# A shorter lag between the up and down projections, with a matching ring of gated activations

A Trainium2 kernel in raw Bass, reviewed for correctness before it was run.

## The reference

~~~python
import numpy as np
import jax
import jax.numpy as jnp
def _softmax(x, axis=-1):
    return jax.nn.softmax(x, axis=axis)
def _gelu(x):
    return jax.nn.gelu(x, approximate=True)
def _silu(x):
    return jax.nn.silu(x)
def _sigmoid(x):
    return jax.nn.sigmoid(x)
def _layernorm(x, axis=-1, eps=1e-05):
    m = jnp.mean(x, axis=axis, keepdims=True)
    v = jnp.var(x, axis=axis, keepdims=True)
    return (x - m) / jnp.sqrt(v + eps)
def _scatter_add(tgt, idx, src, axis=0):
    return tgt.at[idx].add(src)
def _segment_sum(src, seg, n):
    return jax.ops.segment_sum(src, seg, n)
kernel_name = 'mk_adaln_ffn_d1_seqx_r8_c1958a'
def setup_inputs(seed: int=0):
    np.random.seed(seed)
    _w = jnp.asarray
    def _rec_inputs():
        import jax
        import jax.numpy as jnp
        _rk = jax.random.key(seed)
        x = -0.000125 + 0.9999 * jax.random.normal(jax.random.fold_in(_rk, 1), (32, 32, 128), jnp.float32)
        _lenS = 32 - jax.random.randint(jax.random.fold_in(_rk, 7), (32,), 0, max(1, 32 // 4) + 1, jnp.int32)
        _lenS2 = 32 - jax.random.randint(jax.random.fold_in(_rk, 8), (32,), 0, max(1, 32 // 4) + 1, jnp.int32)
        cond_1024 = -0.00493535 + 1.00056 * jax.random.normal(jax.random.fold_in(_rk, 11), (32, 128), jnp.float32)
        return (x, cond_1024)
    x, cond_1024 = _rec_inputs()
    def _L0_cond_setup():
        import jax, jax.numpy as jnp
        import numpy as np
        N, T, D, H = (64, 64, 128, 128)
        key = jax.random.key(seed)
        k1, k2, k3, k4 = jax.random.split(key, 4)
        x = jax.random.normal(k1, (N, T, D), dtype=jnp.float32)
        h0 = jax.random.normal(k2, (N, H), dtype=jnp.float32)
        Wx = jax.random.normal(k3, (D, H), dtype=jnp.float32) / jnp.sqrt(jnp.float32(D))
        Wh = jax.random.normal(k4, (H, H), dtype=jnp.float32) / jnp.sqrt(jnp.float32(H))
        b = jnp.zeros((H,), dtype=jnp.float32)
        return {'x': x, 'h0': h0, 'Wx': Wx, 'Wh': Wh, 'b': b}
    _L0_cond_all = _L0_cond_setup()
    _L0_cond_in = {k: v for k, v in _L0_cond_all.items() if k in ('Wx', 'Wh', 'b')}
    del _L0_cond_all
    def _L0_ffn_setup():
        import jax, jax.numpy as jnp
        import numpy as np
        H = 128
        I = 128
        E = 16
        K = 4
        LIMIT = 7.0
        ALPHA = 1.702
        EPS = 1e-05
        key = jax.random.key(seed)
        ks = jax.random.split(key, 8)
        x = jax.random.normal(ks[0], (2, 64, H), dtype=jnp.float32)
        norm_scale = jnp.ones((H,), dtype=jnp.float32)
        wg = jax.random.normal(ks[1], (H, E), dtype=jnp.float32) * 0.02
        bg = jax.random.normal(ks[2], (E,), dtype=jnp.float32) * 0.02
        w1 = jax.random.normal(ks[3], (E, H, 2 * I), dtype=jnp.float32) * 0.02
        b1 = jax.random.normal(ks[4], (E, 2 * I), dtype=jnp.float32) * 0.02
        w2 = jax.random.normal(ks[5], (E, I, H), dtype=jnp.float32) * 0.02
        b2 = jax.random.normal(ks[6], (E, H), dtype=jnp.float32) * 0.02
        return {'x': x, 'norm_scale': norm_scale, 'wg': wg, 'bg': bg, 'w1': w1, 'b1': b1, 'w2': w2, 'b2': b2}
    _L0_ffn_all = _L0_ffn_setup()
    _L0_ffn_in = {k: v for k, v in _L0_ffn_all.items() if k in ('norm_scale', 'wg', 'bg', 'w1', 'b1', 'w2', 'b2')}
    del _L0_ffn_all
    return {'x': x, 'cond_1024': cond_1024, 'L0_cond_Wx': _L0_cond_in['Wx'], 'L0_cond_Wh': _L0_cond_in['Wh'], 'L0_cond_b': _L0_cond_in['b'], 'L0_ffn_norm_scale': _L0_ffn_in['norm_scale'], 'L0_ffn_wg': _L0_ffn_in['wg'], 'L0_ffn_bg': _L0_ffn_in['bg'], 'L0_ffn_w1': _L0_ffn_in['w1'], 'L0_ffn_b1': _L0_ffn_in['b1'], 'L0_ffn_w2': _L0_ffn_in['w2'], 'L0_ffn_b2': _L0_ffn_in['b2']}
def reference(x, cond_1024, L0_cond_Wx, L0_cond_Wh, L0_cond_b, L0_ffn_norm_scale, L0_ffn_wg, L0_ffn_bg, L0_ffn_w1, L0_ffn_b1, L0_ffn_w2, L0_ffn_b2):
    import jax
    import jax.numpy as jnp
    def _L0_cond_ref(x, h0, Wx, Wh, b):
        import jax, jax.numpy as jnp
        import numpy as np
        N, T, D, H = (64, 64, 128, 128)
        xw = jnp.einsum('ntd,dh->nth', x, Wx) + b
        def step(prev_h, xw_t):
            next_h = jnp.tanh(xw_t + prev_h @ Wh)
            return (next_h, next_h)
        _, hs = jax.lax.scan(step, h0, jnp.swapaxes(xw, 0, 1))
        return jnp.swapaxes(hs, 0, 1)
    def _L0_ffn_ref(x, norm_scale, wg, bg, w1, b1, w2, b2):
        import jax, jax.numpy as jnp
        import numpy as np
        H = 128
        I = 128
        E = 16
        K = 4
        LIMIT = 7.0
        ALPHA = 1.702
        EPS = 1e-05
        shape = x.shape
        xf = x.reshape(-1, shape[-1])
        xn = xf * jax.lax.rsqrt(jnp.mean(xf * xf, axis=-1, keepdims=True) + EPS) * norm_scale
        logits = xn @ wg + bg
        vals, idx = jax.lax.top_k(logits, K)
        gates = jax.nn.softmax(vals, axis=-1)
        gate_full = jnp.einsum('tke,tk->te', jax.nn.one_hot(idx, E, dtype=gates.dtype), gates)
        h = jnp.einsum('th,ehd->etd', xn, w1) + b1[:, None, :]
        a = jnp.minimum(h[..., ::2], LIMIT)
        b = jnp.clip(h[..., 1::2], -LIMIT, LIMIT)
        s = a * jax.nn.sigmoid(ALPHA * a) * (b + 1.0)
        y = jnp.einsum('eti,eih->eth', s, w2) + b2[:, None, :]
        t = jnp.einsum('eth,te->th', y, gate_full)
        return x + t.reshape(shape)
    x = x + _L0_ffn_ref(_L0_cond_ref(x, cond_1024, L0_cond_Wx, L0_cond_Wh, L0_cond_b), L0_ffn_norm_scale, L0_ffn_wg, L0_ffn_bg, L0_ffn_w1, L0_ffn_b1, L0_ffn_w2, L0_ffn_b2)
    return x
_drawn_inputs = setup_inputs
def setup_inputs(seed=0):
    import zlib
    import numpy as np
    out = dict(_drawn_inputs(seed))
    spreads = {'L0_cond_b': (0.0, 0.1), 'L0_ffn_norm_scale': (1.0, 0.6)}
    factors = {'L0_ffn_wg': 4.586,
     'L0_ffn_bg': 8.0,
     'L0_ffn_w1': 4.882,
     'L0_ffn_b1': 8.0,
     'L0_ffn_w2': 4.819,
     'L0_ffn_b2': 6.78}
    for name, (base, spread) in spreads.items():
        noise = np.random.default_rng([zlib.crc32(name.encode()), seed]).standard_normal(out[name].shape)
        drawn = base * np.exp(spread * noise) if base else spread * noise
        out[name] = jnp.asarray(drawn.astype(out[name].dtype))
    for name, factor in factors.items():
        out[name] = (out[name] * factor).astype(out[name].dtype)
    return out
~~~

## The kernel before

This version passed the check below.

~~~python
import concourse.bass as bass
from concourse import mybir
from contextlib import ExitStack
def adaln_rnn_moe_kernel(nc, wx_x, small, bg, w1, w2, b2, out):
    F32 = mybir.dt.float32
    F32R = mybir.dt.float32r
    U32 = mybir.dt.uint32
    ALU = mybir.AluOpType
    ACT = mybir.ActivationFunctionType
    AX = mybir.AxisListType
    H, E, _, I = w1.shape
    D = wx_x.shape[0]
    NTOK = wx_x.shape[1] - H
    N, T = 32, NTOK // 32
    P = 128
    W = 512
    K = 4
    LIMIT, EPS = 7.0, 1e-05
    TL = P // N
    NT = NTOK // P
    NG = 4
    EG = E // NG
    NP = E // 2
    CHUNKS = [2, 2, 4]
    NC = len(CHUNKS)
    TILE0 = [sum(CHUNKS[:c]) for c in range(NC + 1)]
    EXPERTS = [W // (n * P) for n in CHUNKS]
    UNIT0 = [sum(E // r for r in EXPERTS[:c]) for c in range(NC + 1)]
    NU = UNIT0[NC]
    WARM, WARM_START = 512, 5
    LAG = 6
    POOL_LAG = 3
    ACT_DEPTH, SUM_DEPTH = 8, 6
    GROUP0 = list(range(CHUNKS[0])) + list(range(CHUNKS[0], NT + 1, 2))
    W1_SHARED = 3
    XW_AT = [0, 3, 0, 1, 2, 1, 2, 3]
    XW_LATE = 7
    NQ = NT // 2
    PW = 2 * P
    STEP_SLOTS = 2
    W1_AT = 2
    HEAD = TL * CHUNKS[0]
    STATS = [None] + [(TL * 2 * (q + 1) - 1 - HEAD) // STEP_SLOTS + 1 for q in range(1, NQ)]
    RSTD = [None] + [v + 1 for v in STATS[1:]]
    GATES = [0] + [v + 2 for v in STATS[1:]]
    GATES_T = [v + 1 for v in GATES[:-1]] + [None]
    LAST_T = GATES[-1] + 2
    ADD_H = 3
    GATE_HALF = [2, 0, 1, 2]
    GATE_GROUPS = 4
    EQ = E // GATE_GROUPS
    GR = 5 * E
    LOW_AT = 32
    ctx = ExitStack()
    with ctx:
        def sb(name, shape, dt=F32):
            return ctx.enter_context(nc.sbuf_tensor(name, shape, dt))
        def pb(name):
            return ctx.enter_context(nc.psum_tensor(name, [P, W], F32))
        def sem(name):
            return ctx.enter_context(nc.semaphore(name))
        wx_x_sb = sb("wx_x_sb", [D, H + NT * P])
        wx_sb, xT = wx_x_sb[:, 0:H], wx_x_sb[:, H:H + NT * P]
        SM = small.shape[1]
        small_h = sb("small_h", [P, SM + T * N])
        wh_sb = small_h[:, 0:H]
        b_col = small_h[:, H:H + 2]
        b1_sb = small_h[:, H + 2:H + 2 + 2 * E]
        wg_sb = small_h[:, H + 2 + 2 * E:H + 2 + 3 * E]
        hT = small_h[:, SM - N:SM + T * N]
        bg_sb = sb("bg_sb", [P, E])
        b2_sb = sb("b2_sb", [GR, H])
        b2_w = sb("b2_w", [GR, H], F32R)
        w1_sb = sb("w1_sb", [H, E, 2, I])
        w2_sb = sb("w2_sb", [P, E, H])
        warm = nc.const_aps.tensor(1.0, [P, WARM], mybir.dt.bfloat16)
        ident = sb("ident", [P, P])
        zeros = sb("zeros", [P, P])
        ones = sb("ones", [P, 1])
        neg_half = sb("neg_half", [P, 1])
        euler = sb("euler", [P, 2, K - 1])
        limit_col = sb("limit_col", [P, 1])
        iota_e = sb("iota_e", [P, E])
        wg_scaled = sb("wg_scaled", [H, E])
        lim_b1a = sb("lim_b1a", [P, E])
        one_b1b = sb("one_b1b", [P, E])
        w1_hi = sb("w1_hi", [H, E, 2, P], F32R)
        w1_lo = sb("w1_lo", [H, E, 2, P], F32R)
        sq = sb("sq", [H, NT * P])
        xn = sb("xn", [H, NT * P])
        xn_hi = sb("xn_hi", [H, NT * P], F32R)
        xn_lo = sb("xn_lo", [H, NT * P], F32R)
        meansq = sb("meansq", [P, NT])
        rstd = sb("rstd", [P, NT])
        raw = sb("raw", [P, NT, E])
        logits = sb("logits", [P, NT, E])
        top = sb("top", [P, NT, 8])
        top_i = sb("top_i", [P, NT, 8], U32)
        top_f = sb("top_f", [P, NT, K])
        diff = sb("diff", [P, NT, K])
        expo = sb("expo", [P, NT, K])
        den = sb("den", [P, NT])
        inv = sb("inv", [P, NT])
        hot = sb("hot", [P, NT, E, K])
        gate_sum = sb("gate_sum", [P, NT, E])
        gates_w = sb("gates_w", [P, NT, 6 * E])
        gT = sb("gT", [E, NT * P])
        gS = sb("gS", [GR, NT * P], F32R)
        gate_rows = nc.dram_tensor("gate_rows", [NQ, E, PW], F32)
        gate_cols = sb("gate_cols", [P, 3, E, PW])
        lin = sb("lin", [P, 2, W])
        act = sb("act", [P, ACT_DEPTH, W])
        actg = sb("actg", [P, SUM_DEPTH, W])
        yT = sb("yT", [P, NT * P])
        psA = [pb("psA0"), pb("psA1")]
        psB = [pb("psB0"), pb("psB1")]
        psX, psY, psR, psM = pb("psX"), pb("psY"), pb("psR"), pb("psM")
        wx_x0_loaded = sem("wx_x0_loaded")
        small_loaded = sem("small_loaded")
        x1_loaded = sem("x1_loaded")
        x_loaded = sem("x_loaded")
        bg_loaded = sem("bg_loaded")
        b2_loaded = sem("b2_loaded")
        w1_loaded = [sem(f"w1_loaded{g}") for g in range(NG)]
        w2_loaded = [sem(f"w2_loaded{g}") for g in range(NG)]
        ident_ready = sem("ident_ready")
        consts_ready = sem("consts_ready")
        b1_ready = sem("b1_ready")
        wg_ready = sem("wg_ready")
        w1_ready = sem("w1_ready")
        w1_half_ready = sem("w1_half_ready")
        w1_hi_ready = sem("w1_hi_ready")
        m_mm = sem("m_mm")
        sum1_mm = sem("sum1_mm")
        raw_mm = sem("raw_mm")
        raw_read = sem("raw_read")
        m_read = sem("m_read")
        step_mm = sem("step_mm")
        step_done = sem("step_done")
        sq_ready = sem("sq_ready")
        mean_ready = sem("mean_ready")
        xh_ready = sem("xh_ready")
        rstd_ready = sem("rstd_ready")
        xn_hi_ready = sem("xn_hi_ready")
        xn_ready = sem("xn_ready")
        top_ready = sem("top_ready")
        index_ready = sem("index_ready")
        hot_ready = sem("hot_ready")
        inv_ready = sem("inv_ready")
        scale_done = sem("scale_done")
        rows_written = sem("rows_written")
        cols_loaded = [[sem(f"cols_loaded{q}_{k}") for k in range(GATE_GROUPS)] for q in range(NQ)]
        gates_mm = sem("gates_mm")
        gT_ready = sem("gT_ready")
        gS_high = sem("gS_high")
        gS_ready = sem("gS_ready")
        b2_ready = sem("b2_ready")
        a_mm = sem("a_mm")
        b_mm = sem("b_mm")
        y_mm = sem("y_mm")
        y_done = sem("y_done")
        relu_done = sem("relu_done")
        swish_done = sem("swish_done")
        lin_done = sem("lin_done")
        act_done = sem("act_done")
        actg_done = sem("actg_done")
        actg_tail = sem("actg_tail")
        yT_ready = sem("yT_ready")
        stored = sem("stored")
        dve_chain = sem("dve_chain")
        pool_chain = sem("pool_chain")
        block = ctx.enter_context(nc.Block())
        def cols(c):
            return slice(TILE0[c] * P, TILE0[c + 1] * P)
        def tiles(c):
            return slice(TILE0[c], TILE0[c + 1])
        def group_tiles(g):
            return range(GROUP0[g], GROUP0[g + 1])
        def group_cols(g, at=0):
            return slice(at + GROUP0[g] * P, at + GROUP0[g + 1] * P)
        def last_group(c):
            return GROUP0.index(TILE0[c + 1]) - 1
        def pair_tiles(q):
            return range(2 * q, 2 * q + 2)
        def pair_group(q):
            return GROUP0.index(2 * q + 2) - 1
        def first_pair(c):
            return TILE0[c] // 2
        def unit(u):
            c = max(k for k in range(NC) if UNIT0[k] <= u)
            return c, (u - UNIT0[c]) * EXPERTS[c], EXPERTS[c]
        def part(c, k):
            return slice(k * CHUNKS[c] * P, (k + 1) * CHUNKS[c] * P)
        def width(u):
            c, e0, r = unit(u)
            return r * CHUNKS[c] * P
        def pieces(u):
            h = W // 2
            return [slice(0, h), slice(h, W)] if u == NU - 1 else [slice(0, width(u))]
        def y_bank(c):
            return psY if c == 0 else psR
        def y_end(k):
            o = [slice(0, 3 * P), slice(3 * P, W)][k]
            return o, (psM if k else psY)[:, 0:o.stop - o.start]
        def gate_block(u, o):
            c, e0, r = unit(u)
            k = GATE_HALF[first_pair(c)]
            if r > 1:
                return gate_cols[:, k, e0:e0 + r, :]
            return gate_cols[:, k + o.start // PW:k + o.stop // PW, e0, :]
        def by_pair(t):
            return t.rearrange("p (r n) -> p r n", n=PW)
        def gates_here(eng, u):
            c, e0, r = unit(u)
            for q in range(first_pair(c), first_pair(c + 1)):
                for k in range(e0 // EQ, (e0 + r - 1) // EQ + 1):
                    eng.wait_ge(cols_loaded[q][k], 16)
        def w1_low_count(p, a):
            return p + 1 if p < W1_SHARED else 2 * p - W1_SHARED + a + 1
        def steps_at(u, slot):
            t = HEAD + STEP_SLOTS * u + slot
            return [t] if slot < STEP_SLOTS and t < T else []
        def xw_cols(j, n):
            k = XW_AT[j]
            return (psX if j == 1 else psY if j in (0, 3, 4) else psR)[:, k * P:(k + n) * P]
        def step_psum(t):
            k = t % TL
            return xw_cols(t // TL, 1)[:, k * N:(k + 1) * N]
        def at(table, v):
            return [k for k, w in enumerate(table) if w is not None and w == v]
        def psM_turn(what):
            order = [("stats", 0), ("rstd", 0), ("rstd", 1)]
            later = []
            for q in range(1, NQ):
                g = pair_group(q)
                later += [(STATS[q], 1, ("stats", g)), (RSTD[q], 2, ("rstd", g))]
            order += [k[2] for k in sorted(later, key=lambda k: k[:2])]
            return order.index(what) + 1
        def store(eng, o, ps=slice(0, P)):
            eng.dma_start(out[ps, o], yT[ps, o]).then_inc(stored, 16)
        @block.sync
        def _(sp):
            sp.dma_start(wx_x_sb[:, 0:H + P], wx_x[:, 0:H + P]).then_inc(wx_x0_loaded, 16)
            sp.dma_start(wx_x_sb[:, H + P:H + 3 * P], wx_x[:, H + P:H + 3 * P]).then_inc(x1_loaded, 16)
            for g in range(NG):
                ge = slice(g * EG, (g + 1) * EG)
                sp.dma_start(w1_sb[:, ge, :, :], w1[:, ge, :, :]).then_inc(w1_loaded[g], 16)
                if g == 0:
                    sp.dma_start(wx_x_sb[:, H + 3 * P:], wx_x[:, H + 3 * P:]).then_inc(x_loaded, 16)
                if g == 1:
                    sp.dma_start(bg_sb[:, :], bg.partition_broadcast(P)).then_inc(bg_loaded, 16)
            for g in range(NG):
                ge = slice(g * EG, (g + 1) * EG)
                sp.dma_start(w2_sb[:, ge, :], w2[:, ge, :]).then_inc(w2_loaded[g], 16)
            def spread_gates(q):
                qc = slice(q * PW, (q + 1) * PW)
                sp.wait_ge(gT_ready, q + 1)
                sp.dma_start(gate_rows[q, :, :], gT[:, qc]).then_inc(rows_written, 16)
                sp.wait_ge(rows_written, 16 * (q + 1))
                if GATE_HALF[q] in GATE_HALF[:q]:
                    sp.wait_ge(actg_done, UNIT0[1])
                for k in range(GATE_GROUPS):
                    es = slice(k * EQ, (k + 1) * EQ)
                    sp.dma_start(gate_cols[:, GATE_HALF[q], es, :],
                                 gate_rows[q, es, :].partition_broadcast(P)).then_inc(cols_loaded[q][k], 16)
            for q in range(NQ):
                spread_gates(q)
            for c in range(NC - 1):
                sp.wait_ge(yT_ready, c + 1)
                store(sp, cols(c))
            for k in range(2):
                o = slice((NT - 1) * P if k else (NT - 4) * P, NT * P if k else (NT - 1) * P)
                sp.wait_ge(yT_ready, NC + k)
                store(sp, o, slice(0, P) if k == 0 else slice(0, P // 2))
            sp.wait_ge(stored, 16 * (NC + 2))
        @block.gpsimd
        def _(pool):
            chain = [0]
            def link(ins):
                chain[0] += 1
                ins.then_inc(pool_chain, 1)
                pool.wait_ge(pool_chain, chain[0])
            link(nc.gpsimd.memset(zeros[:, :], 0.0))
            nc.gpsimd.affine_select(out=ident[:, :], in_=zeros[:, :], compare_op=ALU.not_equal, fill=1.0, base=0,
                                    pattern=[[-1, P]], channel_multiplier=1).then_inc(ident_ready, 1)
            nc.gpsimd.memset(ones[:, :], 1.0)
            nc.gpsimd.memset(neg_half[:, :], -0.5)
            nc.gpsimd.memset(euler[:, :, :], 2.718281828459045)
            nc.gpsimd.memset(limit_col[:, :], LIMIT)
            nc.gpsimd.memset(expo[:, :, 0:1], 1.0)
            nc.gpsimd.memset(gates_w[:, :, :], 0.0)
            nc.gpsimd.iota(iota_e[:, :], pattern=[[1, E]], base=0, channel_multiplier=0,
                           allow_small_or_imprecise_dtypes=True).then_inc(consts_ready, 1)
            pool.wait_ge(consts_ready, 1)
            def power_rstd(g):
                ts = group_tiles(g)
                if g == 1:
                    pool.wait_ge(mean_ready, 1)
                else:
                    pool.wait_ge(m_read, psM_turn(("stats", g)))
                nc.gpsimd.tensor_tensor(rstd[:, ts.start:ts.stop], meansq[:, ts.start:ts.stop],
                                        neg_half[:, :].to_broadcast([P, len(ts)]), ALU.pow).then_inc(rstd_ready, 1)
            def power_expo(q):
                tq = slice(2 * q, 2 * q + 2)
                pool.wait_ge(top_ready, q + 1)
                chain[0] += 1
                nc.gpsimd.tensor_tensor(expo[:, tq, 1:K], euler[:, :, :], diff[:, tq, 1:K],
                                        ALU.pow).then_inc(pool_chain, 1)
            def place_expo(q):
                pool.wait_ge(pool_chain, chain[0])
                pool.wait_ge(index_ready, q + 1)
                tq = slice(2 * q, 2 * q + 2)
                nc.gpsimd.tensor_tensor(hot[:, tq, :, :], hot[:, tq, :, :],
                                        expo[:, tq, :].rearrange("p j (o k) -> p j o k", o=1)
                                        .to_broadcast([P, 2, E, K]), ALU.mult).then_inc(hot_ready, 1)
            def xn_low(g):
                pool.wait_ge(xn_hi_ready, g + 1)
                pool.wait_ge(m_read, psM_turn(("rstd", g)))
                nc.gpsimd.tensor_tensor(xn_lo[:, group_cols(g)], xn[:, group_cols(g)],
                                        xn_hi[:, group_cols(g)].bitcast(F32), ALU.subtract).then_inc(xn_ready, 1)
            def w1_low(p, a):
                pool.wait_ge(w1_hi_ready, 2 * p + a + 1)
                pe_ = slice(2 * p, 2 * p + 2)
                nc.gpsimd.tensor_tensor(w1_lo[:, pe_, a, :], w1_sb[:, pe_, a, :], w1_hi[:, pe_, a, :].bitcast(F32),
                                        ALU.subtract).then_inc(w1_half_ready, 1)
            def add_residuals(q):
                qc = slice(q * PW, (q + 1) * PW)
                pool.wait_ge(step_done, 2 * TL * (q + 1))
                pool.wait_ge(x_loaded if q else x1_loaded, 16)
                nc.gpsimd.tensor_tensor(xT[:, qc], xT[:, qc], hT[:, N + q * PW:N + (q + 1) * PW],
                                        ALU.add).then_inc(xh_ready, 1)
            def gate_product(u):
                pool.wait_ge(act_done, u + 1)
                gates_here(pool, u)
                if u >= SUM_DEPTH:
                    pool.wait_ge(y_mm, u - SUM_DEPTH + 1)
                w = slice(0, width(u))
                nc.gpsimd.tensor_tensor(by_pair(actg[:, u % SUM_DEPTH, w]), by_pair(act[:, u % ACT_DEPTH, w]),
                                        gate_block(u, w), ALU.mult).then_inc(actg_done, 1)
            w1_low(0, 1)
            power_rstd(0)
            w1_low(1, 1)
            power_rstd(1)
            w1_low(2, 1)
            power_expo(0)
            place_expo(0)
            for p in range(W1_SHARED, NP):
                for a in range(2):
                    w1_low(p, a)
            for v in range(NU - 1 + POOL_LAG):
                for q in at(RSTD, v - 1):
                    xn_low(pair_group(q))
                for q in at(STATS, v):
                    power_rstd(pair_group(q))
                for q in at(RSTD, v):
                    power_expo(q)
                    place_expo(q)
                if v >= POOL_LAG:
                    gate_product(v - POOL_LAG)
                for q in at(GATES, v - 1):
                    add_residuals(q)
        @block.scalar
        def _(acte):
            acte.dma_start(small_h[:, 0:SM], small).then_inc(small_loaded, 16)
            acte.dma_start(b2_sb[:, :], b2).then_inc(b2_loaded, 16)
            acte.wait_ge(ident_ready, 1)
            nc.scalar.activation(act[:, 0, 0:1], zeros[:, 0:1], ACT.Gelu_apprx_sigmoid)
            def tanh(t):
                acte.wait_ge(step_mm, t + 1)
                nc.scalar.activation(hT[:, (t + 1) * N:(t + 2) * N], step_psum(t), ACT.Tanh,
                                     bias=b_col[:, 0:1]).then_inc(step_done, 1)
            def w1_high(k):
                p, a = k // 2, k % 2
                pe_ = slice(2 * p, 2 * p + 2)
                acte.wait_ge(w1_loaded[2 * p // EG], 16)
                nc.scalar.activation(w1_hi[:, pe_, a, :], w1_sb[:, pe_, a, :], ACT.Copy).then_inc(w1_hi_ready, 1)
            def square(g):
                acte.wait_ge(step_done, TL * GROUP0[g + 1])
                nc.scalar.activation(sq[:, group_cols(g)], hT[:, group_cols(g, N)], ACT.Square).then_inc(sq_ready, 1)
            def scale_gates(q):
                acte.wait_ge(inv_ready, q + 1)
                for j in pair_tiles(q):
                    last = nc.scalar.activation(
                        gates_w[:, j, :].rearrange("p (a b e) -> p a b e", a=3, b=2)[:, :, 0, :],
                        gate_sum[:, j, :].rearrange("p (a e) -> p a e", a=1).to_broadcast([P, 3, E]),
                        ACT.Copy, scale=inv[:, j:j + 1])
                last.then_inc(scale_done, 1)
            def copy_gates(q):
                acte.wait_ge(gates_mm, q + 1)
                qc = slice(q * PW, (q + 1) * PW)
                nc.scalar.activation(gT[:, qc], psX[0:E, 0:PW], ACT.Copy).then_inc(gT_ready, 1)
                nc.scalar.activation(gS[:, qc], psX[0:GR, 0:PW], ACT.Copy).then_inc(gS_high, 1)
            acte.wait_ge(small_loaded, 16)
            for t in range(HEAD):
                tanh(t)
                if t == TL:
                    square(0)
                elif t == HEAD - 1:
                    square(1)
                elif W1_AT <= t:
                    w1_high(t - W1_AT - (t > TL))
            acte.wait_ge(consts_ready, 1)
            for k in range(HEAD - W1_AT - 2, 2 * NP):
                w1_high(k)
            for u in range(NU):
                c, e0, r = unit(u)
                if u == 0:
                    acte.wait_ge(b1_ready, 1)
                acte.wait_ge(a_mm, u + 1)
                for k in range(r):
                    if k == 1 and u < LAG:
                        for t in steps_at(u, 0):
                            tanh(t)
                    o = part(c, k)
                    last = nc.scalar.activation(psA[u % 2][:, o], psA[u % 2][:, o], ACT.Relu, scale=-1.0,
                                                bias=lim_b1a[:, e0 + k:e0 + k + 1])
                last.then_inc(relu_done, 1)
                if u >= LAG:
                    for t in steps_at(u, 0):
                        tanh(t)
                for q in range(1, NQ):
                    if GATES[q] + 1 == u:
                        scale_gates(q)
                acte.wait_ge(relu_done, u + 1)
                w = width(u)
                nc.scalar.activation(psA[u % 2][:, 0:w], psA[u % 2][:, 0:w], ACT.Gelu_apprx_sigmoid, scale=-1.0,
                                     bias=limit_col[:, :]).then_inc(swish_done, 1)
                for t in steps_at(u, 1):
                    tanh(t)
                if u == GATES[0]:
                    scale_gates(0)
                for q in at(GATES_T, u):
                    copy_gates(q)
                if u == LAST_T:
                    copy_gates(NQ - 1)
                for q in at(STATS, u + 1):
                    square(pair_group(q))
            acte.wait_ge(yT_ready, NC + 1)
            store(acte, slice((NT - 1) * P, NT * P), slice(P // 2, P))
        @block.vector
        def _(dve):
            chain = [0]
            def link(ins):
                chain[0] += 1
                ins.then_inc(dve_chain, 1)
                dve.wait_ge(dve_chain, chain[0])
            def stats(g):
                ts = group_tiles(g)
                n = len(ts)
                if g == 1:
                    dve.wait_ge(sum1_mm, 1)
                else:
                    dve.wait_ge(m_mm, psM_turn(("stats", g)))
                mean = nc.vector.tensor_scalar(meansq[:, ts.start:ts.stop], (psX if g == 1 else psM)[:, 0:n], 1.0 / H, EPS,
                                               ALU.mult, ALU.add)
                if g < CHUNKS[0]:
                    mean.then_inc(mean_ready if g else m_read, 1)
                else:
                    copy_raw(ts, psM).then_inc(m_read, 1)
            def copy_raw(ts, bank):
                return nc.vector.tensor_copy(raw[:, ts.start:ts.stop, :], bank[:, 16:16 + len(ts) * E]
                                             .rearrange("p (j e) -> p j e", e=E))
            def normalise(g):
                m = psM_turn(("rstd", g))
                dve.wait_ge(m_mm, m)
                h, n = hT[:, group_cols(g, N)], psM[:, 0:len(group_tiles(g)) * P]
                nc.vector.scalar_tensor_tensor(xn_hi[:, group_cols(g)], h, b_col[:, 1:2], n, ALU.mult,
                                               ALU.mult).then_inc(xn_hi_ready, 1)
                nc.vector.scalar_tensor_tensor(xn[:, group_cols(g)], h, b_col[:, 1:2], n, ALU.mult,
                                               ALU.mult).then_inc(m_read, 1)
                if g >= CHUNKS[0]:
                    return
                dve.wait_ge(m_read, m)
                dve.wait_ge(xn_hi_ready, g + 1)
                nc.vector.tensor_tensor(xn_lo[:, group_cols(g)], xn[:, group_cols(g)],
                                        xn_hi[:, group_cols(g)].bitcast(F32), ALU.subtract).then_inc(xn_ready, 1)
            def mark(ins):
                chain[0] += 1
                ins.then_inc(dve_chain, 1)
            def settled():
                dve.wait_ge(dve_chain, chain[0])
            def route_logits(q):
                dve.wait_ge(rstd_ready, pair_group(q) + 1)
                for j in pair_tiles(q):
                    last = nc.vector.scalar_tensor_tensor(logits[:, j, :], raw[:, j, :], rstd[:, j:j + 1], bg_sb[:, :],
                                                          ALU.mult, ALU.add)
                mark(last)
            def route_top(q):
                settled()
                for j in pair_tiles(q):
                    last = nc.vector.max(top[:, j, :], logits[:, j, :])
                mark(last)
            def route_index(q):
                settled()
                ts = slice(2 * q, 2 * q + 2)
                nc.vector.tensor_tensor(diff[:, ts, :], top[:, ts, 0:K], top[:, ts, 0:1].to_broadcast([P, 2, K]),
                                        ALU.subtract).then_inc(top_ready, 1)
                for j in pair_tiles(q):
                    last = nc.vector.max_index(top_i[:, j, :], top[:, j, :], logits[:, j, :])
                mark(last)
            def route_float(q):
                settled()
                mark(nc.vector.tensor_copy(top_f[:, 2 * q:2 * q + 2, :], top_i[:, 2 * q:2 * q + 2, 0:K]))
            def route_hot(q):
                settled()
                ts = slice(2 * q, 2 * q + 2)
                nc.vector.tensor_tensor(
                    hot[:, ts, :, :],
                    iota_e[:, :].rearrange("p (a e o) -> p a e o", a=1, o=1).to_broadcast([P, 2, E, K]),
                    top_f[:, ts, :].rearrange("p j (o k) -> p j o k", o=1).to_broadcast([P, 2, E, K]),
                    ALU.is_equal).then_inc(index_ready, 1)
            def gates_sum(q):
                dve.wait_ge(hot_ready, q + 1)
                ts = slice(2 * q, 2 * q + 2)
                nc.vector.tensor_reduce(gate_sum[:, ts, :], hot[:, ts, :, :], AX.X, ALU.add)
                mark(nc.vector.tensor_reduce(den[:, ts], expo[:, ts, :], AX.X, ALU.add))
            def gates_inverse(q):
                settled()
                nc.vector.reciprocal(inv[:, 2 * q:2 * q + 2], den[:, 2 * q:2 * q + 2]).then_inc(inv_ready, 1)
            def gates_low(q):
                dve.wait_ge(gS_high, q + 1)
                low, qc = slice(LOW_AT, LOW_AT + E), slice(q * PW, (q + 1) * PW)
                nc.vector.tensor_tensor(gS[low, qc], psX[low, 0:PW], gS[low, qc].bitcast(F32),
                                        ALU.subtract).then_inc(gS_ready, 1)
            def close_gates(q):
                gates_sum(q)
                gates_inverse(q)
            def b2_parts():
                dve.wait_ge(b2_loaded, 16)
                mark(nc.vector.tensor_copy(b2_w[:, :], b2_sb[:, :]))
                settled()
                low = slice(GR - E, GR)
                nc.vector.tensor_tensor(b2_w[low, :], b2_sb[low, :], b2_w[low, :].bitcast(F32),
                                        ALU.subtract).then_inc(b2_ready, 1)
            def w1_low(p):
                pe_ = slice(2 * p, 2 * p + 2)
                dve.wait_ge(w1_hi_ready, 2 * p + 1)
                nc.vector.tensor_tensor(w1_lo[:, pe_, 0, :], w1_sb[:, pe_, 0, :], w1_hi[:, pe_, 0, :].bitcast(F32),
                                        ALU.subtract).then_inc(w1_ready, 1)
            def add_h(c):
                dve.wait_ge(y_mm, UNIT0[c + 1])
                dve.wait_ge(xh_ready, first_pair(c + 1))
                nc.vector.tensor_tensor(yT[:, cols(c)], xT[:, cols(c)], y_bank(c)[:, 0:CHUNKS[c] * P],
                                        ALU.add).then_inc(yT_ready, 1)
            dve.wait_ge(small_loaded, 16)
            nc.vector.tensor_scalar(wg_scaled[:, :], wg_sb, b_col[:, 1:2], None, ALU.mult).then_inc(wg_ready, 1)
            nc.vector.tensor_scalar(lim_b1a[:, :], b1_sb[:, 0:E], -1.0, LIMIT, ALU.mult, ALU.add)
            nc.vector.tensor_scalar(one_b1b[:, :], b1_sb[:, E:2 * E], 1.0, None, ALU.add).then_inc(b1_ready, 1)
            b2_parts()
            stats(0)
            w1_low(0)
            normalise(0)
            stats(1)
            dve.wait_ge(raw_mm, 1)
            copy_raw(pair_tiles(0), psB[0]).then_inc(raw_read, 1)
            normalise(1)
            dve.wait_ge(consts_ready, 1)
            dve.wait_ge(bg_loaded, 16)
            route_logits(0)
            route_top(0)
            route_index(0)
            route_float(0)
            route_hot(0)
            w1_low(1)
            w1_low(2)
            close_gates(0)
            for v in range(NU):
                for c in range(NC - 1):
                    if v == UNIT0[c + 1] + LAG + (ADD_H if c == 0 else 0):
                        add_h(c)
                for q in at(RSTD, v - 1):
                    normalise(pair_group(q))
                if v < NU:
                    c, e0, r = unit(v)
                    dve.wait_ge(b_mm, v + 1)
                    for k in range(r):
                        o = part(c, k)
                        last = nc.vector.tensor_scalar(lin[:, v % 2, o], psB[v % 2][:, o],
                                                       one_b1b[:, e0 + k:e0 + k + 1], LIMIT + 1.0, ALU.add, ALU.min)
                    last.then_inc(lin_done, 1)
                for q in at(GATES_T, v - 1):
                    gates_low(q)
                if v == LAST_T + 1:
                    gates_low(NQ - 1)
                for q in at(STATS, v):
                    stats(pair_group(q))
                if v:
                    for q in at(GATES, v):
                        close_gates(q)
                if v < NU:
                    dve.wait_ge(lin_done, v + 1)
                    dve.wait_ge(swish_done, v + 1)
                    if v >= ACT_DEPTH:
                        dve.wait_ge(actg_done, v - ACT_DEPTH + 1)
                    w = width(v)
                    nc.vector.scalar_tensor_tensor(act[:, v % ACT_DEPTH, 0:w], lin[:, v % 2, 0:w], 1.0 - LIMIT,
                                                   psA[v % 2][:, 0:w], ALU.max, ALU.mult).then_inc(act_done, 1)
                for q in at(RSTD, v):
                    route_logits(q)
                    route_top(q)
                    route_index(q)
                    route_float(q)
                    route_hot(q)
            u = NU - 1
            dve.wait_ge(act_done, NU)
            gates_here(dve, u)
            dve.wait_ge(y_mm, u - SUM_DEPTH + 1)
            for o in pieces(u):
                nc.vector.tensor_tensor(by_pair(actg[:, u % SUM_DEPTH, o]), by_pair(act[:, u % ACT_DEPTH, o]), gate_block(u, o),
                                        ALU.mult).then_inc(actg_tail, 1)
            dve.wait_ge(xh_ready, NQ)
            for k in range(2):
                dve.wait_ge(y_done, k + 1)
                o, y = y_end(k)
                o = slice((NT - 4) * P + o.start, (NT - 4) * P + o.stop)
                nc.vector.tensor_tensor(yT[:, o], xT[:, o], y, ALU.add).then_inc(yT_ready, 1)
        @block.tensor
        def _(pe):
            def turn(what):
                if psM_turn(what) > 1:
                    pe.wait_ge(m_read, psM_turn(what) - 1)
            def x_wx(j, n, start=True):
                pe.wait_ge(x_loaded if j > 2 else x1_loaded if j else wx_x0_loaded, 16)
                nc.tensor.matmul(xw_cols(j, n), wx_sb, xT[:, j * P:(j + n) * P], start=start, stop=True,
                                 skip_group_check=True)
            def step(t):
                if t:
                    pe.wait_ge(step_done, t)
                if t == TL * XW_LATE:
                    x_wx(XW_LATE, NT - XW_LATE, start=False)
                nc.tensor.matmul(step_psum(t), wh_sb, hT[:, t * N:(t + 1) * N], start=False, stop=True,
                                 skip_group_check=True).then_inc(step_mm, 1)
            def sums(g):
                pe.wait_ge(sq_ready, g + 1)
                if g != 1:
                    turn(("stats", g))
                bank = psX if g == 1 else psM
                for k, j in enumerate(group_tiles(g)):
                    last = nc.tensor.matmul(bank[:, k:k + 1], sq[:, j * P:(j + 1) * P], ones[:, :], start=True, stop=True)
                return last
            def raw_logits(ts, bank):
                for j in ts:
                    k = j % 2
                    last = nc.tensor.matmul(bank[:, 16 + k * E:16 + (k + 1) * E], hT[:, N + j * P:N + (j + 1) * P],
                                            wg_scaled[:, :], start=True, stop=True)
                return last
            def lay_rstd(g):
                pe.wait_ge(rstd_ready, g + 1)
                turn(("rstd", g))
                for k, j in enumerate(group_tiles(g)):
                    last = nc.tensor.transpose(psM[:, k * P:(k + 1) * P], rstd[:, j:j + 1].to_broadcast([P, P]),
                                               ident[:, :])
                last.then_inc(m_mm, 1)
            def keep_warm(n, w=WARM):
                for _ in range(n):
                    nc.tensor.matmul(psA[1][:, 0:w], warm[:, 0:P], warm[:, 0:w], start=True, stop=True)
            def transpose_gates(q):
                pe.wait_ge(scale_done, q + 1)
                if q:
                    pe.wait_ge(gS_ready, q)
                for k, j in enumerate(pair_tiles(q)):
                    last = nc.tensor.transpose(psX[0:GR, k * P:(k + 1) * P], gates_w[:, j, 0:GR], ident[:, :])
                last.then_inc(gates_mm, 1)
            def up(u, a, bank, done):
                c, e0, r = unit(u)
                passes = ((w1_hi, xn_hi), (w1_lo, xn_hi), (w1_hi, xn_lo))
                order = [(k, m) for k in range(r) for m in range(3)]
                first, end = [(k, 0) for k in range(r)], [(k, 2) for k in range(r)]
                if u == 0 and a == 0:
                    order = sorted(order, key=lambda km: km[1] == 2)
                    first, end = order[:1], order[-1:]
                for k, m in order:
                    if m == 2 and k == 0 and a == 0 and u == UNIT0[c]:
                        pe.wait_ge(xn_ready, last_group(c) + 1)
                    w, x_part = passes[m]
                    last = nc.tensor.matmul(bank[:, part(c, k)], w[:, e0 + k, a, :], x_part[:, cols(c)],
                                            start=((k, m) in first), stop=((k, m) in end))
                last.then_inc(done, 1)
            def y_parts(c):
                if c < NC - 1:
                    return [(slice(0, CHUNKS[c] * P), y_bank(c)[:, 0:CHUNKS[c] * P])]
                return [y_end(k) for k in range(2)]
            def down(u):
                c, e0, r = unit(u)
                n = CHUNKS[c] * P
                if u == UNIT0[c]:
                    if c == 0:
                        pe.wait_ge(b2_ready, 1)
                    elif c == 1:
                        pe.wait_ge(step_done, T)
                    else:
                        pe.wait_ge(yT_ready, 1)
                        pe.wait_ge(m_read, psM_turn(("rstd", pair_group(NQ - 1))))
                    pe.wait_ge(gS_ready, first_pair(c + 1))
                    for o, y in y_parts(c):
                        nc.tensor.matmul(y, b2_w[:, :], gS[:, cols(c)][:, o], start=True, stop=False)
                pe.wait_ge(actg_done, u + 1)
                if c == 0:
                    pe.wait_ge(w2_loaded[(e0 + r - 1) // EG], 16)
                for k in range(r):
                    for o, y in y_parts(c):
                        a = part(c, k) if r > 1 else o
                        last = nc.tensor.matmul(y, w2_sb[:, e0 + k, :], actg[:, u % SUM_DEPTH, a],
                                                start=False, stop=(e0 + k == E - 1))
                last.then_inc(y_mm, 1)
            def down_half(u, k):
                c, e0, r = unit(u)
                o, y = y_end(k)
                if u < NU - 1:
                    pe.wait_ge(actg_done, u + 1)
                else:
                    pe.wait_ge(actg_tail, 2)
                ins = nc.tensor.matmul(y, w2_sb[:, e0, :], actg[:, u % SUM_DEPTH, o],
                                       start=False, stop=(u == NU - 1))
                if u == NU - 1:
                    ins.then_inc(y_done, 1)
            keep_warm(WARM_START)
            x_wx(0, 1)
            pe.wait_ge(small_loaded, 16)
            for t in range(HEAD):
                step(t)
                if t in (1, 2):
                    x_wx(t, 1)
                elif t == TL:
                    x_wx(3, 1)
                elif t == TL + 1:
                    pe.wait_ge(consts_ready, 1)
                    sums(0).then_inc(m_mm, 1)
                elif t == TL + 2:
                    x_wx(4, 1, start=False)
                elif t == HEAD - 1:
                    lay_rstd(0)
            x_wx(5, 1, start=False)
            sums(1).then_inc(sum1_mm, 1)
            pe.wait_ge(wg_ready, 1)
            raw_logits(range(0, 2), psB[0]).then_inc(raw_mm, 1)
            lay_rstd(1)
            x_wx(6, 1, start=False)
            for v in range(NU):
                c, e0, r = unit(v)
                if c == 0:
                    pe.wait_ge(w1_ready if v < W1_SHARED else w1_half_ready, w1_low_count(v, 0))
                if v == UNIT0[c]:
                    pe.wait_ge(xn_hi_ready, last_group(c) + 1)
                if v >= 2:
                    pe.wait_ge(act_done, v - 1)
                up(v, 0, psA[v % 2], a_mm)
                if v < LAG:
                    for t in steps_at(v, 0):
                        step(t)
                if v >= 2:
                    pe.wait_ge(lin_done, v - 1)
                if v == 0:
                    pe.wait_ge(raw_read, 1)
                if c == 0:
                    pe.wait_ge(w1_half_ready, w1_low_count(v, 1))
                up(v, 1, psB[v % 2], b_mm)
                if v >= LAG:
                    for t in steps_at(v, 0):
                        step(t)
                if v < LAG:
                    for q in at(GATES_T, v):
                        transpose_gates(q)
                for q in at(STATS, v):
                    sums(pair_group(q))
                    raw_logits(pair_tiles(q), psM).then_inc(m_mm, 1)
                if v == LAST_T:
                    transpose_gates(NQ - 1)
                if v >= LAG:
                    down(v - LAG)
                    for q in at(GATES_T, v):
                        transpose_gates(q)
                for t in steps_at(v, 1):
                    step(t)
                for q in at(RSTD, v):
                    lay_rstd(pair_group(q))
            rest = range(NU - LAG, NU)
            for u in rest:
                down_half(u, 0)
            for u in rest:
                down_half(u, 1)
def kernel(**inputs):
    import numpy as _np
    import concourse.bacc as _bacc
    from concourse import mybir as _mybir
    from concourse.bass_utils import run_bass_kernel_spmd as _run
    nc = _bacc.Bacc("TRN2", target_bir_lowering=False, num_devices=1)
    f = {k.split("_", 1)[1] if k.startswith("L0_") else k: _np.asarray(v) for k, v in inputs.items()}
    N, T, D = f["x"].shape
    w1 = f["ffn_w1"].reshape(f["ffn_w1"].shape[:2] + (-1, 2))
    b1 = f["ffn_b1"]
    laid = {
        "wx_x": _np.concatenate([f["cond_Wx"], f["x"].transpose(2, 1, 0).reshape(D, T * N)], axis=1),
        "small": _np.concatenate([f["cond_Wh"], f["cond_b"][:, None], f["ffn_norm_scale"][:, None], b1[:, 0::2].T,
                                  b1[:, 1::2].T, f["ffn_wg"], f["cond_1024"].T], axis=1),
        "bg": f["ffn_bg"],
        "w1": w1.transpose(1, 0, 3, 2),
        "w2": f["ffn_w2"].transpose(1, 0, 2),
        "b2": _np.tile(f["ffn_b2"], (5, 1)),
    }
    arrays, args = {}, []
    for name, a in laid.items():
        a = _np.ascontiguousarray(a)
        arrays[f"in_{name}"] = a
        args.append(nc.dram_tensor(f"in_{name}", a.shape, _mybir.dt.from_np(a.dtype), kind="ExternalInput").ap())
    out = nc.dram_tensor("out", (D, T * N), _mybir.dt.float32, kind="ExternalOutput").ap()
    adaln_rnn_moe_kernel(nc, *args, out)
    r = _run(nc, [arrays], core_ids=[0])
    return _np.ascontiguousarray(r.results[0]["out"].reshape(D, T, N).transpose(2, 1, 0))
~~~

## The change

The change starts each down projection five units after its up projection instead of six, and cuts the ring of gated activations (`actg`) from six slots to five to match. Each partial product is summed sooner, the tail after the main loop holds five units instead of six, and one 512-column slot of SBUF is freed. The place of step slot 0 within a trip, the `add_h` calls and the final drain are written in terms of `LAG` and `SUM_DEPTH`, so they move with the constants.

~~~diff
--- before.py
+++ after.py
@@ -27,11 +27,11 @@
     EXPERTS = [W // (n * P) for n in CHUNKS]
     UNIT0 = [sum(E // r for r in EXPERTS[:c]) for c in range(NC + 1)]
     NU = UNIT0[NC]
     WARM, WARM_START = 512, 5
-    LAG = 6
+    LAG = 5
     POOL_LAG = 3
-    ACT_DEPTH, SUM_DEPTH = 8, 6
+    ACT_DEPTH, SUM_DEPTH = 8, 5
     GROUP0 = list(range(CHUNKS[0])) + list(range(CHUNKS[0], NT + 1, 2))
     W1_SHARED = 3
     XW_AT = [0, 3, 0, 1, 2, 1, 2, 3]
     XW_LATE = 7
~~~

## The check

The check is the build for the chip, then a run in the instruction-level simulator with its race detector on. The run must end, and the outputs must be finite and agree with the reference within bounds. The ways it can end:

A. it passes
B. a data race: two accesses to the same memory (SBUF, PSUM or DRAM) that nothing orders, a PSUM bank conflict among them
C. a semaphore race: a wait that different increments can meet, or an increment or clear that is not ordered with a wait and can change what the wait sees
D. deadlock or hang: instructions wait on each other for ever, whether the build finds the cycle, the simulator stops, or the run times out
E. NaN or inf turns up in an output or on the way
F. wrong values: finite, but they differ from the reference by more than the check allows
G. a read of memory that was never written or still holds another tile's data, or an access out of bounds
H. the build refuses the kernel: no space, an operand or instruction that the hardware rules do not allow, or a check of the builder such as low-precision accumulation
I. the chip stops the program with an error

## The review, before the run

Constants: `UNIT0 = [0, 8, 16, 32]`, `NU = 32`, `HEAD = 8`, `STATS = [None, 4, 8, 12]`, `GATES_T = [1, 7, 11, None]`, `LAST_T = 16`.

**The `actg` ring: safe.**
- Pool writes slot `u % 5` after `pool.wait_ge(y_mm, u - SUM_DEPTH + 1)`, which means `down(u-5)` has finished. PE issues that at trip `u`, and of the gated products it needs none later than `gate_product(u-5)`, so the ring makes no cycle.
- The main loop issues `down(0..26)`, so `y_mm` ends at 27. The DVE tail waits for 31-5+1 = 27.
- The tail units 27..31 occupy five different slots.

**Waits and progress: safe.**
- `gate_product(0)` precedes Pool's wait for the group-2 statistics, so `down(0)` at trip 5 can start.
- `add_h(0)` moves to DVE trip 16 and needs `y_mm` 8, which PE reaches at trip 12. `add_h(1)` moves to 21 and needs 16, reached at trip 20.
- `down(16)` at trip 21 waits for `yT_ready` 1 and the last `m_read` turn.
- `gS_ready` reaches 1, 2 and 4 before trips 5, 13 and 21.
- For step 18 at trip 5, PE now issues `step` after `up(5, 1)` and ACT runs `tanh` after the relus. Both sides still agree.

**psR for chunk 1: safe.** `down(8)` moves to trip 13 and keeps `pe.wait_ge(step_done, T)`. Step 31 is at trip 11.

**psX and psM: unchanged.** Gate transposes still wait for `gS_ready`, and statistics still take turns through `m_read`.

**psY for chunk 0: least trust.** `xw_cols` puts tiles 0, 3 and 4 in psY. Tile 4 sits at columns 256..383 and serves steps 16..19. `steps_at` gives t = 8 + 2u + slot, so steps 18 and 19 belong to trip 5.

`y_bank(0)` is also psY. The first `down` of chunk 0 runs `nc.tensor.matmul(y, b2_w[:, :], gS[:, cols(c)][:, o], start=True, stop=False)` on columns 0..255. For `c == 0` it waits only for `b2_ready` and `gS_ready`, and nothing there mentions the recurrence.

With a lag of 6, `down(0)` came at trip 6 after `step(20)`. That step's `pe.wait_ge(step_done, t)` proved `tanh(19)` had finished with psY. With a lag of 5, PE at trip 5 runs `step(18)`, then `down(0)`, then `step(19)`. Two things follow.

1. `tanh(18)` on ACT reads psY columns 320..351 once `step_mm` is 19. PE goes straight on to the bias and w2 matmuls of `down(0)` in the same bank and quadrants. Both gate waits were met long before, and `actg_done` says nothing about `tanh(18)`. The first wait that covers it is in `step(19)`, which is too late. The columns differ, but the Trainium skill's PSUM page says a TensorE write and a ScalarE read in one bank and quadrant collide whichever columns they touch.

2. `start=True` clears the written bits of the whole 2 KiB bank, not only columns 0..255. The product from `x_wx(4, 1, start=False)` still lies in columns 352..383, but its bits are now clear. `step(19)` uses `start=False`, so it overwrites that product. The state at t = 19 becomes tanh(h·Wh + b) without the input term for all 32 sequences, and the error carries into later steps. The result is finite and far outside any reasonable bound.

Other psY traffic is ordered. `tanh(19)` is covered by `step(20)` before `down(1)`, and `add_h(0)` reads after `y_mm` 8.

**Shapes, space and numerics:** the `actg` tile shrinks and no operand shape changes. There are no new uninitialised reads.

The remaining question is which fault is reported first. A race detector that treats a PSUM bank as one resource stops at the PE write against `tanh(18)`. One that compares only bytes lets the run finish with wrong values.

Chances: A 2%, B 60%, C 1%, D 2%, E 1%, F 31%, G 1%, H 1%, I 1%.

Forecast: B

## The result

The version failed with a data race.

~~~text
PsumBankConflict: PSUM bank conflict (core 0): Activation READ(psY) and the earlier PE WRITE(psY) both use PSUM bank 5, partitions 0-31, and nothing orders them: the earlier instruction is PE instruction #118 and engine Activation is only synchronized with PE instructions through #115. Two engines may not access one 2048-byte PSUM bank within the same 32-partition quadrant at the same time, reads included and whether or not their bytes overlap (here partitions 0-127 on PE and 0-127 on Activation): the bank is one single-ported RAM per partition and the hardware does not arbitrate. On trn2 the NEFF runs to completion and NRT reports TRAINIUM_NC_ERROR_TYPE_PSUM_COLLISION (NRT_EXEC_COMPLETED_WITH_ERR, code 1004), a colliding read can return corrupted data and a colliding Activation or DVE write is mostly dropped; measured for every pairing of a PE write, an Activation read or write and a DVE read or write in one block, clean across quadrants and across banks. Order the two with a semaphore wait, or put them on different banks. (neuron-cc's scheduler fences such pairs, in a pass concourse does not run; Tile serializes the accesses to each PSUM bank.)
Prior Instruction I-1151 :  PE Matmult out=[dt.float32@psY_set:[[512, 128], [1, 256]]] in=[dt.float32@actg_set+256:[[2560, 128], [1, 256]], dt.float32@w2_sb_set+128:[[2048, 128], [1, 128]]] start_tensor_calc=False stop_tensor_calc=False tile_size=(128, 128) tile_position=(0, 0)  update:S[y_mm]++1
Current Instruction I-446 : ACT Activation wait:S[step_mm]>=19 out=[dt.float32@small_h_set+786:[[1234, 128], [1, 32]]] in=[dt.float32@psY_set+320:[[512, 128], [1, 32]], dt.float32@small_h_set+128:[[1234, 128], [1, 1]], 1, 0] func=ActivationFunctionType.Tanh  update:S[step_done]++1
~~~

## The repair

A later version passed the same check. Against the failing version:

~~~diff
--- before.py
+++ after.py
@@ -33,7 +33,7 @@
     ACT_DEPTH, SUM_DEPTH = 8, 5
     GROUP0 = list(range(CHUNKS[0])) + list(range(CHUNKS[0], NT + 1, 2))
     W1_SHARED = 3
-    XW_AT = [0, 3, 0, 1, 2, 1, 2, 3]
+    XW_AT = [0, 3, 0, 1, 1, 2, 3, 0]
     XW_LATE = 7
     NQ = NT // 2
     PW = 2 * P
@@ -222,7 +222,7 @@
             return [t] if slot < STEP_SLOTS and t < T else []
         def xw_cols(j, n):
             k = XW_AT[j]
-            return (psX if j == 1 else psY if j in (0, 3, 4) else psR)[:, k * P:(k + n) * P]
+            return (psX if j == 1 else psY if j in (0, 3) else psR)[:, k * P:(k + n) * P]
         def step_psum(t):
             k = t % TL
             return xw_cols(t // TL, 1)[:, k * N:(k + 1) * N]
@@ -627,7 +627,7 @@
                 if t:
                     pe.wait_ge(step_done, t)
                 if t == TL * XW_LATE:
-                    x_wx(XW_LATE, NT - XW_LATE, start=False)
+                    x_wx(XW_LATE, NT - XW_LATE)
                 nc.tensor.matmul(step_psum(t), wh_sb, hT[:, t * N:(t + 1) * N], start=False, stop=True,
                                  skip_group_check=True).then_inc(step_mm, 1)
             def sums(g):
~~~

## Which parts matter

Each of these was run through the same check:

- only the part of the repair at lines 36 to 36 (from `XW_AT = [0, 3, 0, 1, 2, 1, 2, 3]`) of the failing version: failed with a data race, as before
- only the part of the repair at lines 225 to 225 (from `return (psX if j == 1 else psY if j in (0, 3, 4) else psR)[:, k * P:(k`) of the failing version: gave wrong values ("output 0 (32, 32, 128): relative error 5.002e-01 (under 2e-2 is asked for); farthest at (9, 16, 6): 2.94427490234375 for -5.43772029876709")
- only the part of the repair at lines 630 to 630 (from `x_wx(XW_LATE, NT - XW_LATE, start=False)`) of the failing version: failed with a data race, as before
- the repair without its part at lines 36 to 36 (from `XW_AT = [0, 3, 0, 1, 2, 1, 2, 3]`) of the failing version: gave wrong values ("output 0 (32, 32, 128): relative error 5.002e-01 (under 2e-2 is asked for); farthest at (9, 16, 6): 2.94427490234375 for -5.43772029876709")
- the repair without its part at lines 225 to 225 (from `return (psX if j == 1 else psY if j in (0, 3, 4) else psR)[:, k * P:(k`) of the failing version: failed with a data race, as before
- the repair without its part at lines 630 to 630 (from `x_wx(XW_LATE, NT - XW_LATE, start=False)`) of the failing version: gave wrong values ("output 0 (32, 32, 128): relative error 3.443e-01 (under 2e-2 is asked for); farthest at (27, 29, 57): 8.179801940917969 for -0.38873112201690674")

## Why

**The fault.** `xw_cols` places tiles 0, 3 and 4 of the input product in `psY`, and `y_bank(0)` makes `psY` the accumulator of the first chunk's down projection. With `LAG = 5`, `down(0)` starts before the recurrence has left that bank.

`steps_at` gives t = 8 + 2u + slot, so steps 18 and 19 belong to trip 5. On that trip PE issues `up(5, 0)`, `up(5, 1)`, `step(18)`, `down(0)`, `step(19)`. The first `down` of chunk 0 waits for `b2_ready`, `gS_ready`, `actg_done` and `w2_loaded`. None of these follows `tanh(18)` on ACT. The first PE wait that covers that read is `pe.wait_ge(step_done, t)` in `step(19)`, after the writes.

**The message.** The ACT instruction waits for `step_mm` 19 and reads `psY` from column 320. Tile 4 starts at column 256 and step 18 is its third step, so 256 + 2·32 = 320. The PE instruction writes `psY` columns 0 to 255 from `actg_set+256` and `w2_sb_set+128`: the second half of slot 0 with expert 1, the last matmul of `down(0)`. After `step(18)` come the bias matmul, expert 0 and expert 1. Three matmuls fit the step from #115 to #118, if #115 is `step(18)`.

With `LAG = 6`, `down(0)` followed `step(20)`, whose wait proved `tanh(19)` done.

**The repair.** It keeps the lag of 5 and the five `actg` slots, and moves tile 4 to `psR`.

- `psY if j in (0, 3)` removes the conflict. Tile 3 ends at step 15, and `step(18)` waits for `step_done` 18 before `down(0)`. Alone, this line ends the race but gives wrong values: `XW_AT` still puts tiles 4 and 6 in slot 2 of `psR`, and `x_wx(6, 1, start=False)` adds to tile 4's product. The farthest error lies at time 16, tile 4's first step.
- The new `XW_AT` gives tiles 4, 5 and 6 slots 1, 2 and 3 of `psR`, and puts tile 7 in slot 0, where tile 2 was. Alone, it leaves tile 4 in `psY` and the race stays.
- `x_wx(XW_LATE, NT - XW_LATE)` starts tile 7 with `start=True`, because tile 2's sums and written bits remain in slot 0. Without this line the values are wrong, farthest at time 29, inside tile 7. Clearing the bank there is harmless: `step(28)` has waited for `step_done` 28, so `tanh(27)` has read its result.

All three lines are needed. The `xw_cols` line cures the race; the other two make its new layout correct. The repair without its `XW_AT` part gives the same error figure as the `xw_cols` line alone, which agrees with the start flag mattering because tile 7 reuses slot 0. For chunk 1, `down(8)` still waits for `step_done` T before it writes `psR`.

Going back to the two old constants gives the version that passed. The `SUM_DEPTH` change has no part in this ordering: `down(0)` reads slot 0 at either depth, and the order of PE's instructions on trip 5 depends on `LAG` and not on `SUM_DEPTH`.

**Not settled.** The bias matmul's `start=True` should also clear the written bits under step 19's product in columns 352 to 383, so `step(19)` would overwrite it. The check stopped before any output showed this (not run).

## On a chip

It would do harm. The Trainium skill's page "PSUM — Partial Sum Buffer" says a TensorE write and a ScalarE read that overlap in time in one bank and quadrant raise `PSUM_COLLISION` (status 1004) and mostly give the reader wrong data, disjoint columns included; whether they overlap here depends on timing, but the code puts the `down(0)` matmuls directly after `step(18)`. By the same page, the `start=True` bias matmul clears written bits over the whole bank, so step 19 would lose its input term with no error even if the accesses missed each other.

## The review in hindsight

The review named the fault and the right letter. The deciding step was to turn the lag into trip numbers, "PE at trip 5 runs `step(18)`, then `down(0)`, then `step(19)`", and then to ask which PE wait covers `tanh(18)`. It found the first one in `step(19)`, "which is too late". Its columns 320..351 and its wait of `step_mm` 19 are those in the tool's message.

It also showed why the old lag was safe: `step(20)` came before `down(0)` and carried the missing wait. That explains how a bank shared by two uses could pass before the change.

Its second effect, the cleared bits under step 19, follows from the code and the PSUM page, but no run isolates it. The review kept the choice between the two outcomes open and leaned on a detector that treats a bank as one resource. The message confirms that reading with "whether or not their bytes overlap". No step in it is shown to be wrong.

## What to carry to other kernels

When a pipeline lag changes, list every buffer and PSUM bank that the moved stage shares with other work, and find the wait that now proves the old user finished. An order that held only because another instruction happened to come first can vanish with one constant.
Check by whole bank and quadrant: disjoint columns neither prevent a collision nor protect another group's written bits from a `start=True` matmul. When a tile moves to another bank, recheck the slot numbers and start flags there too, since moving it alone ended this race and left wrong values.
